# A change to a kernel

A Trainium2 kernel in Tile. Each change is traced through the code before it is run; then its result is given, and at the end why.

## The inputs

The reference program's inputs, by name, type and shape:

~~~text
x: float32 [16, 512, 512]
ctx_768: float32 [16, 120, 384]
g_xattn: float32 [1]
g_ffn: float32 [1]
L0_xattn_Wq: float32 [512, 512]
L0_xattn_bq: float32 [512]
L0_xattn_Wk: float32 [384, 512]
L0_xattn_bk: float32 [512]
L0_xattn_Wv: float32 [384, 512]
L0_xattn_bv: float32 [512]
L0_xattn_Wo: float32 [512, 512]
L0_xattn_bo: float32 [512]
L0_ffn_weight_q: int8 [512, 512]
L0_ffn_weight_scale: float32 [512]
L0_ffn_bias: float32 [512]
~~~

## The kernel

This version passes the check below.

~~~python
from contextlib import ExitStack
import concourse.bass as bass
import concourse.tile as tile
from concourse import mybir, bass_isa
from concourse.masks import make_identity
from concourse._compat import with_exitstack
FP = mybir.dt.float32
HP = mybir.dt.float16
I8 = mybir.dt.int8
I32 = mybir.dt.int32
AF = mybir.ActivationFunctionType
ALU = mybir.AluOpType
AX = mybir.AxisListType
PSUM = bass.MemoryType.PSUM
B, S, D, DC, KV = 16, 512, 512, 384, 120
NS = S // 128
NJ = 4
NG = 4
CQ = D // 128
CK = DC // 128
MAGIC = 12582912.0
PERIOD = 43.0
PBUFS = 4
XBUFS = 4
QSBUFS = 4
XQ_SHARED = False
MSH = 2.0 ** -15
EXPMASK = 0x7F800000
@with_exitstack
def flamingo(ctx, tc, x, y, g_x, g_f, Wq, bq, Wk, bk, Wv, bv, Wo, bo, w8, wsc, fb, out):
    nc = tc.nc
    act, dve, pool, pe, sp = nc.scalar, nc.vector, nc.gpsimd, nc.tensor, nc.sync
    cp = ctx.enter_context(tc.tile_pool(name="const", bufs=1))
    xp = ctx.enter_context(tc.tile_pool(name="xp", bufs=XBUFS))
    fp = ctx.enter_context(tc.tile_pool(name="fp", bufs=2))
    ffp = ctx.enter_context(tc.tile_pool(name="ffp", bufs=4))
    hp = ctx.enter_context(tc.tile_pool(name="hp", bufs=1))
    qsp = ctx.enter_context(tc.tile_pool(name="qsp", bufs=QSBUFS))
    pp = ctx.enter_context(tc.tile_pool(name="pp", bufs=PBUFS))
    op = ctx.enter_context(tc.tile_pool(name="op", bufs=4))
    sm = ctx.enter_context(tc.tile_pool(name="sm", bufs=3))
    ps_s = ctx.enter_context(tc.tile_pool(name="ps_s", bufs=2, space=PSUM))
    ps_o = ctx.enter_context(tc.tile_pool(name="ps_o", bufs=1, space=PSUM))
    ps_g = ctx.enter_context(tc.tile_pool(name="ps_g", bufs=2, space=PSUM))
    x_v = x.rearrange("b (p s) d -> b p s d", s=NS)
    o_v = out.rearrange("b (p s) d -> b p s d", s=NS)
    xt = {}
    def load_x(b):
        xt[b] = xp.tile([128, NS, D], FP, tag="x", name=f"x{b}")
        sp.dma_start(out=xt[b], in_=x_v[b])
    load_x(0)
    wf_q = [pp.tile([128, 2, D], FP, tag="P", name=f"wfq{i}") for i in range(2)]
    for i in range(2):
        act.dma_start(out=wf_q[i], in_=Wq[256 * i : 256 * i + 256, :].rearrange("(c p) n -> p c n", p=128))
    bias3 = cp.tile([128, 3, NJ], FP)
    for i, v in enumerate((bq, bk, bv)):
        act.dma_start(out=bias3[:, i, :], in_=v.rearrange("(j p) -> p j", p=128))
    gates = cp.tile([128, 2], FP)
    act.dma_start(out=gates[:, 0:1], in_=g_x.partition_broadcast(128))
    act.dma_start(out=gates[:, 1:2], in_=g_f.partition_broadcast(128))
    tg = cp.tile([128, 2], FP)
    act.activation(tg, gates, AF.Tanh)
    mhalf = cp.tile([128, NS], FP)
    pool.memset(mhalf, -0.5)
    magic = cp.tile([128, 1], FP)
    pool.memset(magic, MAGIC)
    ident = cp.tile([128, 128], HP)
    make_identity(nc, ident)
    sel = cp.tile([KV, NG, 32], FP)
    pool.memset(sel, 0.0)
    for g in range(NG):
        pool.memset(sel[:, g].rearrange("p (a b) -> p a b", b=NG)[:, :, g : g + 1], 1.0)
    ks = [cp.tile([97, NG, NJ, KV], HP, name=f"ks{i}") for i in range(2)]
    kd = cp.tile([128, NJ, NG, KV], HP)
    pool.memset(kd, 0.0)
    yhl = cp.tile([128, 2, DC], HP)
    for i in range(2):
        pool.memset(ks[i][96:97], -(2.0 ** 15))
    pool.memset(yhl, 0.0)
    stat = cp.tile([128, 8], FP)
    sall = cp.tile([128, 8], FP)
    part = cp.tile([128, 8], FP)
    def amax(dst, src, ax):
        dve.tensor_reduce(dst, src, ax, ALU.max, apply_absolute_value=True)
    for i in range(2):
        amax(part[:, i : i + 1], wf_q[i], AX.XY)
    dve.tensor_tensor(stat[:, 0:1], part[:, 0:1], part[:, 1:2], ALU.max)
    amax(stat[:, 1:2], bias3[:, 0, :], AX.X)
    pool.partition_all_reduce(sall[:, 0:2], stat[:, 0:2], 128, bass_isa.ReduceOp.max)
    def pow2(dst, src):
        dve.tensor_scalar(dst, src, 1e-12, None, ALU.max)
        dve.tensor_single_scalar(dst.bitcast(I32), dst.bitcast(I32), EXPMASK, ALU.bitwise_and)
    tq = cp.tile([128, 1], FP)
    dve.scalar_tensor_tensor(tq, sall[:, 1:2], 1.0 / 512, sall[:, 0:1], ALU.mult, ALU.add)
    p_q = cp.tile([128, 1], FP)
    pow2(p_q, tq)
    s_q = cp.tile([128, 1], FP)
    dve.reciprocal(s_q, p_q)
    dve.tensor_scalar(s_q, s_q, 8.0, None, ALU.mult)
    bq4 = cp.tile([128, NJ], FP)
    dve.tensor_scalar(bq4, bias3[:, 0, :], s_q, 4.0, ALU.mult, ALU.mult)
    w_q = cp.tile([128, 2, CQ, D], HP)
    w_k = cp.tile([128, 2, CK, D], HP)
    w_v = cp.tile([128, 2, CK, D], HP)
    w_o = cp.tile([128, 2, CQ, D], HP)
    def split(wt, c0, n, src, s):
        act.activation(wt[:, 0, c0 : c0 + n, :], src, AF.Copy, scale=s)
        dve.scalar_tensor_tensor(
            wt[:, 1, c0 : c0 + n, :], src, s, wt[:, 0, c0 : c0 + n, :], ALU.mult, ALU.subtract
        )
    for i in range(2):
        split(w_q, 2 * i, 2, wf_q[i], s_q)
    y_f = y.rearrange("b k d -> (b k d)").rearrange("(p f) -> p f", p=128)
    NYF = B * KV * DC // 128
    yp = cp.tile([128, 6], FP)
    for i in range(6):
        yt = qsp.tile([128, NYF // 6], FP, tag="qs", name=f"ys{i}")
        sp.dma_start(out=yt, in_=y_f[:, i * (NYF // 6) : (i + 1) * (NYF // 6)])
        amax(yp[:, i : i + 1], yt, AX.X)
    amax(stat[:, 7:8], yp, AX.X)
    def load_k(w, nm):
        ts = [pp.tile([128, 2, D], FP, tag="P", name=f"wf{nm}{i}") for i in range(2)]
        act.dma_start(out=ts[0], in_=w[0:256, :].rearrange("(c p) n -> p c n", p=128))
        act.dma_start(out=ts[1][:, 0:1, :], in_=w[256:384, :].rearrange("(c p) n -> p c n", p=128))
        return ts
    wf_k = load_k(Wk, "k")
    wf_v = load_k(Wv, "v")
    for i, ts in ((2, wf_k), (4, wf_v)):
        amax(part[:, i : i + 1], ts[0], AX.XY)
        amax(part[:, i + 1 : i + 2], ts[1][:, 0, :], AX.X)
        dve.tensor_tensor(stat[:, i : i + 1], part[:, i : i + 1], part[:, i + 1 : i + 2], ALU.max)
    amax(stat[:, 3:4], bias3[:, 1, :], AX.X)
    amax(stat[:, 5:6], bias3[:, 2, :], AX.X)
    wf_o = [hp.tile([128, 2, D], FP, tag=t, name=f"wfo{i}") for i, t in enumerate(("oh", "ol"))]
    for j in range(NJ):
        for i in range(2):
            act.dma_start(
                out=wf_o[i][32 * j : 32 * j + 32],
                in_=Wo[128 * j + 64 * i : 128 * j + 64 * i + 64, :].rearrange("(g d) n -> d g n", d=32),
            )
    for i in range(2):
        amax(part[:, i : i + 1], wf_o[i], AX.XY)
    dve.tensor_tensor(stat[:, 6:7], part[:, 0:1], part[:, 1:2], ALU.max)
    pool.partition_all_reduce(sall[:, 2:8], stat[:, 2:8], 128, bass_isa.ReduceOp.max)
    pv = cp.tile([128, 6], FP)
    dve.tensor_scalar(pv[:, 0:1], sall[:, 2:3], 1e-12, None, ALU.max)
    dve.tensor_scalar(pv[:, 1:2], sall[:, 4:5], 1e-12, None, ALU.max)
    dve.tensor_scalar(pv[:, 2:4], sall[:, 6:8], 1e-12, None, ALU.max)
    ay = cp.tile([128, 1], FP)
    dve.tensor_scalar(ay, sall[:, 7:8], float(DC), None, ALU.mult)
    dve.scalar_tensor_tensor(pv[:, 4:5], sall[:, 2:3], ay, sall[:, 3:4], ALU.mult, ALU.add)
    dve.scalar_tensor_tensor(pv[:, 5:6], sall[:, 4:5], ay, sall[:, 5:6], ALU.mult, ALU.add)
    pow2(pv, pv)
    iv = cp.tile([128, 6], FP)
    dve.reciprocal(iv, pv)
    s8 = cp.tile([128, 4], FP)
    dve.tensor_scalar(s8, iv[:, 0:4], 8.0, None, ALU.mult)
    s_y = s8[:, 3:4]
    py64 = cp.tile([128, 1], FP)
    dve.tensor_scalar(py64, pv[:, 3:4], 1.0 / 64, None, ALU.mult)
    s_k = cp.tile([128, 1], FP)
    dve.tensor_scalar(s_k, iv[:, 4:5], 2.0 ** 9, None, ALU.mult)
    c_k = cp.tile([128, 1], FP)
    dve.scalar_tensor_tensor(c_k, pv[:, 0:1], py64, s_k, ALU.mult, ALU.mult)
    c_v = cp.tile([128, 1], FP)
    dve.tensor_tensor(c_v, pv[:, 1:2], py64, ALU.mult)
    bks = cp.tile([128, NJ], FP)
    dve.tensor_scalar(bks, bias3[:, 1, :], s_k, None, ALU.mult)
    s_o = cp.tile([128, 1], FP)
    dve.tensor_scalar(s_o, iv[:, 5:6], 2.0 ** 13, None, ALU.mult)
    c_o = cp.tile([128, 1], FP)
    dve.scalar_tensor_tensor(c_o, pv[:, 5:6], 2.0 ** -16, pv[:, 2:3], ALU.mult, ALU.mult)
    dve.tensor_tensor(c_o, c_o, tg[:, 0:1], ALU.mult)
    e_s = cp.tile([128, 1], FP)
    dve.scalar_tensor_tensor(e_s, pv[:, 4:5], (32.0 ** -0.5) / (32.0 * 512.0), p_q, ALU.mult, ALU.mult)
    split(w_k, 0, 2, wf_k[0], s8[:, 0:1])
    split(w_k, 2, 1, wf_k[1][:, 0:1, :], s8[:, 0:1])
    split(w_v, 0, 2, wf_v[0], s8[:, 1:2])
    split(w_v, 2, 1, wf_v[1][:, 0:1, :], s8[:, 1:2])
    for i in range(2):
        split(w_o, 2 * i, 2, wf_o[i], s8[:, 2:3])
    bvb = cp.tile([KV, D], FP)
    act.dma_start(out=bvb, in_=bv.partition_broadcast(KV))
    bob = cp.tile([128, D], FP)
    act.dma_start(out=bob, in_=bo.partition_broadcast(128))
    wsg = cp.tile([128, D], FP)
    act.dma_start(out=wsg, in_=wsc.partition_broadcast(128))
    fbb = cp.tile([128, D], FP)
    act.dma_start(out=fbb, in_=fb.partition_broadcast(128))
    dve.tensor_scalar(bob, bob, tg[:, 0:1], None, ALU.mult)
    dve.tensor_scalar(wsg, wsg, tg[:, 1:2], None, ALU.mult)
    dve.tensor_scalar(fbb, fbb, tg[:, 1:2], None, ALU.mult)
    w8t = pp.tile([128, CQ * D // 4], I32, tag="P", name="w8t")
    act.dma_start(out=w8t.rearrange("p (c n) -> p c n", c=CQ), in_=w8.rearrange("(c p) n -> p c n", p=128))
    w8h = pp.tile([128, CQ * D], HP, tag="P", name="w8h")
    pool.tensor_copy(w8h, w8t.bitcast(I8))
    w_f = cp.tile([128, CQ * CQ, 128], HP)
    sp.dma_start_transpose(w_f, w8h)
    w_fv = w_f.rearrange("p (o i) n -> p i o n", i=CQ)
    plan = []
    base = [0.0]
    def at(t, f, *args):
        plan.append((base[0] + t, len(plan), f, args))
    def rstd_of(mv, tagp):
        ve = sm.tile([128, NS], FP, tag=tagp + "ve", name="ve")
        pool.tensor_scalar(ve, mv[:, :, 1], 1e-5, None, ALU.add)
        r0 = sm.tile([128, NS], FP, tag=tagp + "r0", name="r0")
        pool.tensor_tensor(r0, ve, mhalf, ALU.pow)
        t = sm.tile([128, NS], FP, tag=tagp + "t", name="t")
        pool.tensor_tensor(t, r0, r0, ALU.mult)
        pool.tensor_tensor(t, t, ve, ALU.mult)
        pool.tensor_scalar(t, t, -0.5, 1.5, ALU.mult, ALU.add)
        return r0, t
    xT, V, QS, qhl, OT = {}, {}, {}, {}, {}
    def plan_A(b):
        box = {}
        def stats(s):
            if box.get("st") is None:
                box["st"] = sm.tile([128, NS, 6], FP, tag="st1", name="st1")
                box["mv"] = sm.tile([128, NS, 2], FP, tag="mv1", name="mv1")
            dve.bn_stats(box["st"][:, s, :], xt[b][:, s, :])
            dve.bn_aggr(box["mv"][:, s, :], box["st"][:, s, :])
        def scal1():
            box["rt"] = rstd_of(box["mv"], "a")
        def scal2():
            box["r4"] = sm.tile([128, NS], FP, tag="r4", name="r4")
            dve.scalar_tensor_tensor(box["r4"], box["rt"][0], 4.0, box["rt"][1], ALU.mult, ALU.mult)
        def norm(s):
            box["xf", s] = ffp.tile([128, D], FP, tag="f", name="xf")
            dve.tensor_scalar(
                box["xf", s], xt[b][:, s, :], box["mv"][:, s, 0:1], box["r4"][:, s : s + 1],
                ALU.subtract, ALU.mult,
            )
        def high(s):
            if box.get("xh") is None:
                box["xh"] = hp.tile([128, NS, D], HP, tag="xh", name="xh")
            act.activation(box["xh"][:, s, :], box["xf", s], AF.Copy)
        def low(s):
            if box.get("xl") is None:
                box["xl"] = hp.tile([128, NS, D], HP, tag="xl", name="xl")
            pool.tensor_tensor(box["xl"][:, s, :], box["xf", s], box["xh"][:, s, :], ALU.subtract)
        def addb(s):
            pool.tensor_tensor(xt[b][:, s, :], xt[b][:, s, :], bob, ALU.add)
        def tr(i):
            t = hp.tile([128, NS * CQ, 128], HP, tag=f"xT{i}", name=f"xT{i}")
            sp.dma_start_transpose(t, box[("xh", "xl")[i]].rearrange("p s d -> p (s d)"))
            xT[b, i] = t.rearrange("d (s c) p -> d c s p", c=CQ)
        if b:
            at(-60, load_x, b)
        for s in range(NS):
            at(-40 + 0.7 * s, stats, s)
        at(-37, scal1)
        at(-35.6, scal2)
        for s in range(NS):
            at(-35.4 + 1.6 * s, norm, s)
            at(-34.9 + 1.6 * s, high, s)
            at(-34.3 + 1.6 * s, low, s)
            at(-9 + 1.25 * s, addb, s)
        at(-28.9, tr, 0)
        at(-27.2, tr, 1)
    def plan_K(b):
        i = b % 2
        box = {}
        def ld():
            box["y"] = hp.tile([KV, DC], FP, tag="y", name="yt")
            sp.dma_start(out=box["y"], in_=y[b])
        def yhigh():
            act.activation(yhl[0:KV, 0, :], box["y"], AF.Copy, scale=s_y[0:KV])
        def ylow():
            dve.scalar_tensor_tensor(
                yhl[0:KV, 1, :], box["y"], s_y[0:KV], yhl[0:KV, 0, :], ALU.mult, ALU.subtract
            )
        def tr():
            box["yT"] = hp.tile([128, 2, CK, 128], HP, tag="yT", name="yT")
            sp.dma_start_transpose(
                box["yT"].rearrange("d h c p -> d (h c) p"), yhl.rearrange("p h d -> p (h d)")
            )
        def kproj():
            yT = box["yT"]
            pk = ps_g.tile([128, NJ, KV], FP, tag="g", name="pk")
            for j in range(NJ):
                n = 0
                for c in range(CK):
                    for (wi, yi) in ((0, 0), (0, 1), (1, 0)):
                        pe.matmul(
                            pk[:, j, :], w_k[:, wi, c, 128 * j : 128 * j + 128], yT[:, yi, c, 0:KV],
                            start=n == 0, stop=n == 3 * CK - 1,
                        )
                        n += 1
            box["pk"] = pk
        def kfull():
            box["kf"] = hp.tile([128, NJ, KV], FP, tag="kf", name="kf")
            dve.scalar_tensor_tensor(
                box["kf"], box["pk"], c_k, bks.unsqueeze(2).to_broadcast([128, NJ, KV]),
                ALU.mult, ALU.add,
            )
        def khigh():
            box["kh"] = hp.tile([128, NJ, KV], HP, tag="kh", name="kh")
            act.activation(box["kh"], box["kf"], AF.Copy)
        def klow():
            box["kl"] = hp.tile([128, NJ, KV], HP, tag="kl", name="kl")
            pool.tensor_tensor(box["kl"], box["kf"], box["kh"], ALU.subtract)
        def dkd(g):
            r = slice(32 * g, 32 * g + 32)
            sp.dma_start(out=kd[r, :, g, :], in_=box["kh"][r])
        def dks(g):
            r = slice(32 * g, 32 * g + 32)
            sp.dma_start(out=ks[i][0:32, g], in_=box["kh"][r])
            sp.dma_start(out=ks[i][32:64, g], in_=box["kh"][r])
            sp.dma_start(out=ks[i][64:96, g], in_=box["kl"][r])
        def vproj():
            yT = box["yT"]
            box["pv"] = pvv = ps_g.tile([KV, D], FP, tag="g", name="pvv")
            n = 0
            for c in range(CK):
                for (yi, wi) in ((0, 0), (0, 1), (1, 0)):
                    pe.matmul(
                        pvv, yT[:, yi, c, 0:KV], w_v[:, wi, c, :], start=n == 0, stop=n == 3 * CK - 1
                    )
                    n += 1
        def vfull():
            V[b] = fp.tile([KV, D], FP, tag="V", name="V")
            dve.scalar_tensor_tensor(V[b], box["pv"], c_v[0:KV], bvb, ALU.mult, ALU.add)
        at(-66, ld)
        at(-50, yhigh)
        at(-49.3, ylow)
        at(-48.5, tr)
        at(-40.5, kproj)
        at(-38.3, kfull)
        at(-37.6, khigh)
        at(-37, klow)
        for g in range(NG):
            at(-36.9 + 0.7 * g, dkd, g)
            at(-26 + 2 * g, dks, g)
        at(-7.0, vproj)
        at(-5.0, vfull)
    def plan_Q(b):
        box = {}
        def proj(j):
            box["p", j] = pq = ps_g.tile([128, S], FP, tag="g", name="pq")
            n = 0
            for c in range(CQ):
                for (wi, xi) in ((0, 0), (0, 1), (1, 0)):
                    pe.matmul(
                        pq.rearrange("p (s t) -> p s t", t=128),
                        w_q[:, wi, c, 128 * j : 128 * j + 128], xT[b, xi][:, c],
                        start=n == 0, stop=n == 3 * CQ - 1,
                    )
                    n += 1
        def high(j):
            if qhl.get(b) is None:
                qhl[b] = fp.tile([128, NJ, S], HP, tag="qh", name="qh")
            act.activation(qhl[b][:, j, :], box["p", j], AF.Identity, bias=bq4[:, j : j + 1])
        def low(j):
            if box.get("ql") is None:
                box["ql"] = hp.tile([128, NJ, S], HP, tag="xl", name="ql")
            dve.scalar_tensor_tensor(
                box["ql"][:, j, :], box["p", j], bq4[:, j : j + 1], qhl[b][:, j, :],
                ALU.add, ALU.subtract,
            )
        def stack(g):
            t = qsp.tile([97, NJ, S], HP, tag="qs", name=f"qs{b}_{g}")
            QS[b, g] = t
            r = slice(32 * g, 32 * g + 32)
            sp.dma_start(out=t[0:32], in_=qhl[b][r])
            sp.dma_start(out=t[32:64], in_=box["ql"][r])
            sp.dma_start(out=t[64:96], in_=qhl[b][r])
        def mx(j, s, n):
            if n == 2:
                pm = ps_s.tile([128, 2, 512], FP, tag="s", name="pm")
            else:
                pm = ps_g.tile([128, 1, 512], FP, tag="g", name="pm")
            box["m", j, s] = pm
            for k in range(n):
                pe.matmul(pm[:, k, 0 : NG * KV], qhl[b][:, j, 128 * (s + k) : 128 * (s + k) + 128],
                          kd[:, j], start=True, stop=True)
        def red(j, s, n):
            if box.get("M") is None:
                box["M"] = sm.tile([128, NS, NG, NJ], FP, tag="M", name="M")
            pm = box["m", j, s][:, :, 0 : NG * KV].rearrange("p s (g k) -> p s g k", k=KV)
            dve.tensor_reduce(box["M"][:, s : s + n, :, j], pm, AX.X, ALU.max)
        def mh():
            box["Mh"] = sm.tile([128, NS, NG * NJ], HP, tag="Mh", name="Mh")
            dve.tensor_scalar(box["Mh"], box["M"].rearrange("p s g j -> p s (g j)"), MSH, None, ALU.mult)
        def mt():
            box["pmt"] = pmt = ps_g.tile([16, S], FP, tag="g", name="pmt")
            for s in range(NS):
                pe.matmul(pmt[:, 128 * s : 128 * s + 128], box["Mh"][:, s, :], ident, start=True, stop=True)
        def me():
            box["mT"] = hp.tile([16, S], HP, tag="mT", name="mT")
            act.activation(box["mT"], box["pmt"], AF.Copy)
        def row(g):
            sp.dma_start(out=QS[b, g][96:97], in_=box["mT"][4 * g : 4 * g + 4, :])
        for j in range(NJ):
            t = -24.6 + 2.7 * j
            at(t, proj, j)
            at(t + 2.7, high, j)
            at(t + 3.3, low, j)
            n = 2 if j < 2 else 1
            for s in range(0, NS, n):
                at(-21 + 1.05 * (NS * j + s), mx, j, s, n)
                at(-20.65 + 1.05 * (NS * j + s), red, j, s, n)
        for g in range(NG):
            at(-13 + 2 * g, stack, g)
            at(-3.2 + 0.66 * g, row, g)
        at(-4.4, mh)
        at(-4.2, mt)
        at(-3.8, me)
    def plan_D(b):
        i = b % 2
        box = {}
        P = {}
        def sc(g, h):
            box["s", g, h] = pss = ps_s.tile([KV, 2, S], FP, tag="s", name="pss")
            for k in range(2):
                j = 2 * h + k
                pe.matmul(pss[:, k, :], ks[i][:, g, j, :], QS[b, g][:, j, :], start=True, stop=True)
        def ex(g, h):
            P[g, h] = pp.tile([KV, 2, S], FP, tag="P", name="P")
            act.activation(P[g, h], box["s", g, h], AF.Exp, scale=e_s[0:KV])
        def av(g):
            if box.get("den") is None:
                box["den"] = ps_o.tile([128, S], FP, tag="den", name="den")
            box["o"] = po = ps_o.tile([128, S], FP, tag="o", name="po")
            for j in range(NJ):
                r = slice(32 * j, 32 * j + 32)
                pe.matmul(po[r], V[b][:, 128 * j + 32 * g : 128 * j + 32 * g + 32],
                          P[g, j // 2][:, j % 2, :], start=True, stop=True, tile_position=(0, 32 * j))
            for j in range(NJ):
                r = slice(32 * j, 32 * j + 32)
                pe.matmul(box["den"][r], sel[:, g, :], P[g, j // 2][:, j % 2, :],
                          start=g == 0, stop=g == NG - 1, tile_position=(0, 32 * j))
        def ev(g):
            box["u", g] = op.tile([128, S], FP, tag="ou", name="ou")
            act.activation(box["u", g], box["o"], AF.Copy, scale=s_o)
        def rec():
            box["rc"] = hp.tile([128, S], FP, tag="rc", name="rc")
            dve.reciprocal(box["rc"], box["den"])
        def shuf(g):
            box["R", g] = ffp.tile([128, D], FP, tag="f", name="R")
            dve.stream_shuffle(box["R", g], box["rc"], [g] * 32)
        def mul(g):
            pool.tensor_tensor(box["u", g], box["u", g], box["R", g], ALU.mult)
        def high(g):
            if OT.get((b, 0)) is None:
                OT[b, 0] = hp.tile([128, NG, S], HP, tag="oh", name="oh")
            act.activation(OT[b, 0][:, g, :], box["u", g], AF.Copy)
        def low(g):
            if OT.get((b, 1)) is None:
                OT[b, 1] = hp.tile([128, NG, S], HP, tag="ol", name="ol")
            pool.tensor_tensor(OT[b, 1][:, g, :], box["u", g], OT[b, 0][:, g, :], ALU.subtract)
        for g in range(NG):
            for h in range(2):
                t = 1.5 + 2.05 * (2 * g + h)
                at(t, sc, g, h)
                at(t + 0.6, ex, g, h)
            at(t + 1.5, av, g)
            at(t + 3.5, ev, g)
            at(22.4 + 0.65 * g, shuf, g)
            tm = (23.0, 24.1, 26.4, 28.7)[g]
            at(tm, mul, g)
            at(tm + 1.3, high, g)
            at((25.3, 27.6, 29.9, 31.0)[g], low, g)
        at(19, rec)
    def plan_W(b):
        box = {}
        def wo(p, g):
            if g == 0:
                box["w", p] = ps_s.tile([128, 2, D], FP, tag="s", name="pw")
            for k in range(2):
                s = 2 * p + k
                for n, (oi, wi) in enumerate(((0, 0), (0, 1), (1, 0))):
                    pe.matmul(box["w", p][:, k, :], OT[b, oi][:, g, 128 * s : 128 * s + 128],
                              w_o[:, wi, g, :], start=g == 0 and n == 0, stop=g == NG - 1 and n == 2)
        def res(p):
            x1 = xt[b][:, 2 * p : 2 * p + 2, :]
            dve.scalar_tensor_tensor(x1, box["w", p], c_o, x1, ALU.mult, ALU.add)
        def st2(s):
            if box.get("st") is None:
                for k, n in (("st", 6), ("mv", 2)):
                    box[k] = sm.tile([128, NS, n], FP, tag=k + "2", name=k)
                for k in ("am", "nm"):
                    box[k] = sm.tile([128, NS], FP, tag=k, name=k)
            dve.bn_stats(box["st"][:, s, :], xt[b][:, s, :])
            dve.bn_aggr(box["mv"][:, s, :], box["st"][:, s, :])
        def neg(s):
            pool.tensor_scalar(box["nm"][:, s : s + 1], box["mv"][:, s, 0:1], -1.0, None, ALU.mult)
        def cen(s):
            if box.get("xc") is None:
                box["xc"] = hp.tile([128, NS, D], FP, tag="xc", name="xc")
            act.activation(box["xc"][:, s, :], xt[b][:, s, :], AF.Identity, bias=box["nm"][:, s : s + 1])
        def mxa(s):
            amax(box["am"][:, s : s + 1], box["xc"][:, s, :], AX.X)
        def addb(s):
            pool.tensor_tensor(xt[b][:, s, :], xt[b][:, s, :], fbb, ALU.add)
        def scal1():
            r0, t = rstd_of(box["mv"], "w")
            box["r"] = sm.tile([128, NS], FP, tag="r2", name="r2")
            pool.tensor_tensor(box["r"], r0, t, ALU.mult)
        def scal2():
            a = sm.tile([128, NS], FP, tag="a2", name="a2")
            dve.tensor_tensor(a, box["am"], box["r"], ALU.mult)
            dve.tensor_scalar(a, a, 1e-6, None, ALU.max)
            box["a"] = a
            ra = sm.tile([128, NS], FP, tag="ra", name="ra")
            dve.reciprocal(ra, a)
            box["qs"] = sm.tile([128, NS], FP, tag="qsc", name="qsc")
            dve.scalar_tensor_tensor(box["qs"], ra, 127.0, box["r"], ALU.mult, ALU.mult)
        def scal3():
            box["xs"] = sm.tile([128, NS], FP, tag="xs", name="xs")
            pool.tensor_scalar(box["xs"], box["a"], 1.0 / 127.0, None, ALU.mult)
        def quant(s):
            xc = box["xc"]
            act.activation(xc[:, s, :], xc[:, s, :], AF.Identity, bias=magic, scale=box["qs"][:, s : s + 1])
        def integ(s):
            if box.get("q") is None:
                box["q"] = hp.tile([128, NS, D], HP, tag="xT0" if XQ_SHARED else "xq", name="xq")
            dve.tensor_scalar(box["q"][:, s, :], box["xc"][:, s, :], MAGIC, None, ALU.subtract)
        def tr():
            box["T"] = hp.tile([128, NS * CQ, 128], HP, tag="xqT", name="xqT")
            sp.dma_start_transpose(box["T"], box["q"].rearrange("p s d -> p (s d)"))
        def ffn(s):
            box["f", s] = pf = ps_g.tile([128, D], FP, tag="g", name="pf")
            for c in range(CQ):
                pe.matmul(pf.rearrange("p (o n) -> p o n", n=128), box["T"][:, s * CQ + c, :],
                          w_fv[:, c], start=c == 0, stop=c == CQ - 1)
        def deq(s):
            box["t", s] = ffp.tile([128, D], FP, tag="f", name="t")
            dve.scalar_tensor_tensor(
                box["t", s], box["f", s], box["xs"][:, s : s + 1], wsg, ALU.mult, ALU.mult
            )
        def fin(s):
            pool.tensor_tensor(xt[b][:, s, :], xt[b][:, s, :], box["t", s], ALU.add)
        def store():
            sp.dma_start(out=o_v[b], in_=xt[b])
        for p in range(2):
            for g in range(NG):
                at(29 + 5.6 * p + 1.4 * g, wo, p, g)
            at(36 + 6.8 * p, res, p)
        for s in range(NS):
            t = 37.3 + 6.8 * (s // 2) + 0.7 * (s % 2)
            at(t, st2, s)
            at(t + 0.9, neg, s)
            at(t + 1.2, cen, s)
            at(t + 2.0, mxa, s)
            at(48.5 + 1.25 * s, addb, s)
            at(48.4 + 0.72 * s, quant, s)
            at(49.2 + 0.72 * s, integ, s)
            at(56.5 + 1.7 * s, ffn, s)
            at(57.5 + 1.7 * s, deq, s)
            at(58.3 + 1.7 * s, fin, s)
        at(46.0, scal1)
        at(47.6, scal2)
        at(48.2, scal3)
        at(52.2, tr)
        at(66, store)
    for b in range(B):
        base[0] = PERIOD * b
        for p in (plan_A, plan_K, plan_Q, plan_D, plan_W):
            p(b)
    for _, _, f, args in sorted(plan, key=lambda p: p[:2]):
        f(*args)
_INS = [
    "x", "ctx_768", "g_xattn", "g_ffn", "L0_xattn_Wq", "L0_xattn_bq", "L0_xattn_Wk", "L0_xattn_bk",
    "L0_xattn_Wv", "L0_xattn_bv", "L0_xattn_Wo", "L0_xattn_bo", "L0_ffn_weight_q",
    "L0_ffn_weight_scale", "L0_ffn_bias",
]
def build(nc, args):
    with tile.TileContext(nc) as tc, tc.manual_schedule():
        flamingo(tc, *args)
def kernel(**inputs):
    import numpy as _np
    import concourse.bacc as _bacc
    from concourse.bass_utils import run_bass_kernel_spmd as _run
    nc = _bacc.Bacc("TRN2", target_bir_lowering=False, num_devices=1)
    arrays, args = {}, []
    for name in _INS:
        a = _np.ascontiguousarray(inputs[name])
        if a.dtype.itemsize == 1:
            a = a.view(_np.int32)
        arrays[f"in_{name}_dram"] = a
        args.append(
            nc.dram_tensor(f"in_{name}_dram", a.shape, mybir.dt.from_np(a.dtype), kind="ExternalInput").ap()
        )
    args.append(nc.dram_tensor("out_0_dram", (B, S, D), FP, kind="ExternalOutput").ap())
    build(nc, args)
    r = _run(nc, [arrays], core_ids=[0])
    return r.results[0]["out_0_dram"]
~~~

## The check

Each version is built for the chip and then run in the instruction-level simulator with its race detector on. The run must end, and the outputs must be finite and agree with the reference within bounds. A version can fail by a data race, a semaphore race, a deadlock, NaN or inf, wrong values, a read of memory that it has not written, or a refusal by the build. The simulator fills memory that was never written with NaN and refuses most reads of bytes that still belong to an earlier tile. Tile gives a tile its slot at its first write; tiles of one tag take their slots in the order in which the code first writes them, while other ready work may be reordered; a deadlock over slots is found when the kernel is built.

## Change 1, to the kernel above

~~~diff
--- before.py
+++ after.py
@@ -45,162 +45,218 @@
     x_v = x.rearrange("b (p s) d -> b p s d", s=NS)
     o_v = out.rearrange("b (p s) d -> b p s d", s=NS)
     xt = {}
-    def load_x(b):
-        xt[b] = xp.tile([128, NS, D], FP, tag="x", name=f"x{b}")
-        sp.dma_start(out=xt[b], in_=x_v[b])
-    load_x(0)
-    wf_q = [pp.tile([128, 2, D], FP, tag="P", name=f"wfq{i}") for i in range(2)]
-    for i in range(2):
-        act.dma_start(out=wf_q[i], in_=Wq[256 * i : 256 * i + 256, :].rearrange("(c p) n -> p c n", p=128))
+    plan = []
+    base = [0.0]
+    def at(t, f, *args):
+        plan.append((base[0] + t, len(plan), f, args))
     bias3 = cp.tile([128, 3, NJ], FP)
-    for i, v in enumerate((bq, bk, bv)):
-        act.dma_start(out=bias3[:, i, :], in_=v.rearrange("(j p) -> p j", p=128))
     gates = cp.tile([128, 2], FP)
-    act.dma_start(out=gates[:, 0:1], in_=g_x.partition_broadcast(128))
-    act.dma_start(out=gates[:, 1:2], in_=g_f.partition_broadcast(128))
     tg = cp.tile([128, 2], FP)
-    act.activation(tg, gates, AF.Tanh)
     mhalf = cp.tile([128, NS], FP)
-    pool.memset(mhalf, -0.5)
     magic = cp.tile([128, 1], FP)
-    pool.memset(magic, MAGIC)
     ident = cp.tile([128, 128], HP)
-    make_identity(nc, ident)
     sel = cp.tile([KV, NG, 32], FP)
-    pool.memset(sel, 0.0)
-    for g in range(NG):
-        pool.memset(sel[:, g].rearrange("p (a b) -> p a b", b=NG)[:, :, g : g + 1], 1.0)
     ks = [cp.tile([97, NG, NJ, KV], HP, name=f"ks{i}") for i in range(2)]
     kd = cp.tile([128, NJ, NG, KV], HP)
-    pool.memset(kd, 0.0)
     yhl = cp.tile([128, 2, DC], HP)
-    for i in range(2):
-        pool.memset(ks[i][96:97], -(2.0 ** 15))
-    pool.memset(yhl, 0.0)
+    part = cp.tile([128, 16], FP)
     stat = cp.tile([128, 8], FP)
     sall = cp.tile([128, 8], FP)
-    part = cp.tile([128, 8], FP)
-    def amax(dst, src, ax):
-        dve.tensor_reduce(dst, src, ax, ALU.max, apply_absolute_value=True)
-    for i in range(2):
-        amax(part[:, i : i + 1], wf_q[i], AX.XY)
-    dve.tensor_tensor(stat[:, 0:1], part[:, 0:1], part[:, 1:2], ALU.max)
-    amax(stat[:, 1:2], bias3[:, 0, :], AX.X)
-    pool.partition_all_reduce(sall[:, 0:2], stat[:, 0:2], 128, bass_isa.ReduceOp.max)
-    def pow2(dst, src):
-        dve.tensor_scalar(dst, src, 1e-12, None, ALU.max)
-        dve.tensor_single_scalar(dst.bitcast(I32), dst.bitcast(I32), EXPMASK, ALU.bitwise_and)
-    tq = cp.tile([128, 1], FP)
-    dve.scalar_tensor_tensor(tq, sall[:, 1:2], 1.0 / 512, sall[:, 0:1], ALU.mult, ALU.add)
     p_q = cp.tile([128, 1], FP)
-    pow2(p_q, tq)
     s_q = cp.tile([128, 1], FP)
-    dve.reciprocal(s_q, p_q)
-    dve.tensor_scalar(s_q, s_q, 8.0, None, ALU.mult)
     bq4 = cp.tile([128, NJ], FP)
-    dve.tensor_scalar(bq4, bias3[:, 0, :], s_q, 4.0, ALU.mult, ALU.mult)
+    pv = cp.tile([128, 6], FP)
+    iv = cp.tile([128, 6], FP)
+    s8 = cp.tile([128, 4], FP)
+    ay = cp.tile([128, 1], FP)
+    py64 = cp.tile([128, 1], FP)
+    s_k = cp.tile([128, 1], FP)
+    c_k = cp.tile([128, 1], FP)
+    c_v = cp.tile([128, 1], FP)
+    bks = cp.tile([128, NJ], FP)
+    s_o = cp.tile([128, 1], FP)
+    c_o = cp.tile([128, 1], FP)
+    e_s = cp.tile([128, 1], FP)
     w_q = cp.tile([128, 2, CQ, D], HP)
     w_k = cp.tile([128, 2, CK, D], HP)
     w_v = cp.tile([128, 2, CK, D], HP)
     w_o = cp.tile([128, 2, CQ, D], HP)
-    def split(wt, c0, n, src, s):
-        act.activation(wt[:, 0, c0 : c0 + n, :], src, AF.Copy, scale=s)
-        dve.scalar_tensor_tensor(
-            wt[:, 1, c0 : c0 + n, :], src, s, wt[:, 0, c0 : c0 + n, :], ALU.mult, ALU.subtract
-        )
-    for i in range(2):
-        split(w_q, 2 * i, 2, wf_q[i], s_q)
-    y_f = y.rearrange("b k d -> (b k d)").rearrange("(p f) -> p f", p=128)
-    NYF = B * KV * DC // 128
-    yp = cp.tile([128, 6], FP)
-    for i in range(6):
-        yt = qsp.tile([128, NYF // 6], FP, tag="qs", name=f"ys{i}")
-        sp.dma_start(out=yt, in_=y_f[:, i * (NYF // 6) : (i + 1) * (NYF // 6)])
-        amax(yp[:, i : i + 1], yt, AX.X)
-    amax(stat[:, 7:8], yp, AX.X)
-    def load_k(w, nm):
-        ts = [pp.tile([128, 2, D], FP, tag="P", name=f"wf{nm}{i}") for i in range(2)]
-        act.dma_start(out=ts[0], in_=w[0:256, :].rearrange("(c p) n -> p c n", p=128))
-        act.dma_start(out=ts[1][:, 0:1, :], in_=w[256:384, :].rearrange("(c p) n -> p c n", p=128))
-        return ts
-    wf_k = load_k(Wk, "k")
-    wf_v = load_k(Wv, "v")
-    for i, ts in ((2, wf_k), (4, wf_v)):
-        amax(part[:, i : i + 1], ts[0], AX.XY)
-        amax(part[:, i + 1 : i + 2], ts[1][:, 0, :], AX.X)
-        dve.tensor_tensor(stat[:, i : i + 1], part[:, i : i + 1], part[:, i + 1 : i + 2], ALU.max)
-    amax(stat[:, 3:4], bias3[:, 1, :], AX.X)
-    amax(stat[:, 5:6], bias3[:, 2, :], AX.X)
-    wf_o = [hp.tile([128, 2, D], FP, tag=t, name=f"wfo{i}") for i, t in enumerate(("oh", "ol"))]
-    for j in range(NJ):
+    w_f = cp.tile([128, CQ * CQ, 128], HP)
+    w_fv = w_f.rearrange("p (o i) n -> p i o n", i=CQ)
+    bvb = cp.tile([KV, D], FP)
+    bob = cp.tile([128, D], FP)
+    wsg = cp.tile([128, D], FP)
+    fbb = cp.tile([128, D], FP)
+    s_y = s8[:, 3:4]
+    def load_x(b):
+        xt[b] = xp.tile([128, NS, D], FP, tag="x", name=f"x{b}")
+        sp.dma_start(out=xt[b], in_=x_v[b])
+    def amax(dst, src, ax):
+        dve.tensor_reduce(dst, src, ax, ALU.max, apply_absolute_value=True)
+    def pow2(dst, src):
+        dve.tensor_scalar(dst, src, 1e-12, None, ALU.max)
+        dve.tensor_single_scalar(dst.bitcast(I32), dst.bitcast(I32), EXPMASK, ALU.bitwise_and)
+    def plan_S():
+        wf = {}
+        y_f = y.rearrange("b k d -> (b k d)").rearrange("(p f) -> p f", p=128)
+        NYF = B * KV * DC // 128 // 6
+        src = {"q": Wq, "k": Wk, "v": Wv}
+        dst = {"q": w_q, "k": w_k, "v": w_v, "o": w_o}
+        nch = {"q": CQ, "k": CK, "v": CK, "o": CQ}
+        scl = {"q": s_q, "k": s8[:, 0:1], "v": s8[:, 1:2], "o": s8[:, 2:3]}
+        col = {"q": 0, "k": 2, "v": 4, "o": 6}
+        def consts():
+            pool.memset(mhalf, -0.5)
+            pool.memset(magic, MAGIC)
+            make_identity(nc, ident)
+            pool.memset(sel, 0.0)
+            for g in range(NG):
+                pool.memset(sel[:, g].rearrange("p (a b) -> p a b", b=NG)[:, :, g : g + 1], 1.0)
+            pool.memset(yhl, 0.0)
+            pool.memset(kd, 0.0)
+        def krow(i):
+            pool.memset(ks[i][96:97], -(2.0 ** 15))
+        def ld(w, i):
+            n = min(2, nch[w] - 2 * i)
+            if w == "o":
+                wf[w, i] = hp.tile([128, 2, D], FP, tag=("oh", "ol")[i], name=f"wf{w}{i}")
+                for j in range(NJ):
+                    act.dma_start(
+                        out=wf[w, i][32 * j : 32 * j + 32],
+                        in_=Wo[128 * j + 64 * i : 128 * j + 64 * i + 64, :].rearrange("(g d) n -> d g n", d=32),
+                    )
+            else:
+                wf[w, i] = pp.tile([128, 2, D], FP, tag="P", name=f"wf{w}{i}")
+                act.dma_start(
+                    out=wf[w, i][:, 0:n, :],
+                    in_=src[w][256 * i : 256 * i + 128 * n, :].rearrange("(c p) n -> p c n", p=128),
+                )
+        def mx(w, i):
+            n = min(2, nch[w] - 2 * i)
+            amax(part[:, col[w] + i : col[w] + i + 1], wf[w, i][:, 0:n, :], AX.XY)
+        def hi(w, i):
+            n = min(2, nch[w] - 2 * i)
+            act.activation(dst[w][:, 0, 2 * i : 2 * i + n, :], wf[w, i][:, 0:n, :], AF.Copy, scale=scl[w])
+        def lo(w, i):
+            n = min(2, nch[w] - 2 * i)
+            dve.scalar_tensor_tensor(
+                dst[w][:, 1, 2 * i : 2 * i + n, :], wf[w, i][:, 0:n, :], scl[w],
+                dst[w][:, 0, 2 * i : 2 * i + n, :], ALU.mult, ALU.subtract,
+            )
+        def ldb():
+            for i, v in enumerate((bq, bk, bv)):
+                act.dma_start(out=bias3[:, i, :], in_=v.rearrange("(j p) -> p j", p=128))
+        def ldg():
+            act.dma_start(out=gates[:, 0:1], in_=g_x.partition_broadcast(128))
+            act.dma_start(out=gates[:, 1:2], in_=g_f.partition_broadcast(128))
+        def ldrow(dst, v, n):
+            act.dma_start(out=dst, in_=v.partition_broadcast(n))
+        def gate():
+            act.activation(tg, gates, AF.Tanh)
+        def statq():
+            amax(stat[:, 1:2], bias3[:, 0, :], AX.X)
+            dve.tensor_tensor(stat[:, 0:1], part[:, 0:1], part[:, 1:2], ALU.max)
+        def allq():
+            pool.partition_all_reduce(sall[:, 0:2], stat[:, 0:2], 128, bass_isa.ReduceOp.max)
+        def scaleq():
+            dve.scalar_tensor_tensor(p_q, sall[:, 1:2], 1.0 / 512, sall[:, 0:1], ALU.mult, ALU.add)
+            pow2(p_q, p_q)
+            dve.reciprocal(s_q, p_q)
+            dve.tensor_scalar(s_q, s_q, 8.0, None, ALU.mult)
+            dve.tensor_scalar(bq4, bias3[:, 0, :], s_q, 4.0, ALU.mult, ALU.mult)
+        def ldy(i):
+            wf["y", i] = qsp.tile([128, NYF], FP, tag="qs", name=f"ys{i}")
+            sp.dma_start(out=wf["y", i], in_=y_f[:, i * NYF : (i + 1) * NYF])
+        def mxy(i):
+            amax(part[:, 10 + i : 11 + i], wf["y", i], AX.X)
+        def stats():
+            amax(stat[:, 3:4], bias3[:, 1, :], AX.X)
+            amax(stat[:, 5:6], bias3[:, 2, :], AX.X)
+            for w in "kvo":
+                c = col[w]
+                dve.tensor_tensor(stat[:, c : c + 1], part[:, c : c + 1], part[:, c + 1 : c + 2], ALU.max)
+            amax(stat[:, 7:8], part[:, 10:16], AX.X)
+        def alls():
+            pool.partition_all_reduce(sall[:, 2:8], stat[:, 2:8], 128, bass_isa.ReduceOp.max)
+        def scales():
+            dve.tensor_scalar(ay, sall[:, 7:8], float(DC), None, ALU.mult)
+            dve.tensor_copy(pv[:, 0:1], sall[:, 2:3])
+            dve.tensor_copy(pv[:, 1:2], sall[:, 4:5])
+            dve.tensor_copy(pv[:, 2:4], sall[:, 6:8])
+            dve.scalar_tensor_tensor(pv[:, 4:5], sall[:, 2:3], ay, sall[:, 3:4], ALU.mult, ALU.add)
+            dve.scalar_tensor_tensor(pv[:, 5:6], sall[:, 4:5], ay, sall[:, 5:6], ALU.mult, ALU.add)
+            pow2(pv, pv)
+            dve.reciprocal(iv, pv)
+            dve.tensor_scalar(s8, iv[:, 0:4], 8.0, None, ALU.mult)
+            dve.tensor_scalar(py64, pv[:, 3:4], 1.0 / 64, None, ALU.mult)
+            dve.tensor_scalar(s_k, iv[:, 4:5], 2.0 ** 9, None, ALU.mult)
+            dve.scalar_tensor_tensor(c_k, pv[:, 0:1], py64, s_k, ALU.mult, ALU.mult)
+            dve.tensor_scalar(bks, bias3[:, 1, :], s_k, None, ALU.mult)
+        def scales2():
+            dve.tensor_tensor(c_v, pv[:, 1:2], py64, ALU.mult)
+            dve.tensor_scalar(s_o, iv[:, 5:6], 2.0 ** 13, None, ALU.mult)
+            dve.scalar_tensor_tensor(
+                e_s, pv[:, 4:5], (32.0 ** -0.5) / (32.0 * 512.0), p_q, ALU.mult, ALU.mult
+            )
+            dve.scalar_tensor_tensor(c_o, pv[:, 5:6], 2.0 ** -16, pv[:, 2:3], ALU.mult, ALU.mult)
+            dve.tensor_tensor(c_o, c_o, tg[:, 0:1], ALU.mult)
+        def gated(dst, i):
+            dve.tensor_scalar(dst, dst, tg[:, i : i + 1], None, ALU.mult)
+        def ldf():
+            wf["f"] = pp.tile([128, CQ * D // 4], I32, tag="P", name="w8t")
+            act.dma_start(
+                out=wf["f"].rearrange("p (c n) -> p c n", c=CQ), in_=w8.rearrange("(c p) n -> p c n", p=128)
+            )
+        def castf():
+            wf["h"] = pp.tile([128, CQ * D], HP, tag="P", name="w8h")
+            pool.tensor_copy(wf["h"], wf["f"].bitcast(I8))
+        def trf():
+            sp.dma_start_transpose(w_f, wf["h"])
+        t = -86
+        at(t, load_x, 0)
+        at(t, ld, "q", 0)
+        at(t + 0.7, ld, "q", 1)
+        at(t + 0.7, consts)
+        at(t + 1.3, ldb)
+        at(t + 3, ldg)
+        at(t + 4, gate)
+        for i in range(6):
+            at(t + 1 + 1.7 * i, ldy, i)
+            at(t + 11 + 1.7 * i, mxy, i)
         for i in range(2):
-            act.dma_start(
-                out=wf_o[i][32 * j : 32 * j + 32],
-                in_=Wo[128 * j + 64 * i : 128 * j + 64 * i + 64, :].rearrange("(g d) n -> d g n", d=32),
-            )
-    for i in range(2):
-        amax(part[:, i : i + 1], wf_o[i], AX.XY)
-    dve.tensor_tensor(stat[:, 6:7], part[:, 0:1], part[:, 1:2], ALU.max)
-    pool.partition_all_reduce(sall[:, 2:8], stat[:, 2:8], 128, bass_isa.ReduceOp.max)
-    pv = cp.tile([128, 6], FP)
-    dve.tensor_scalar(pv[:, 0:1], sall[:, 2:3], 1e-12, None, ALU.max)
-    dve.tensor_scalar(pv[:, 1:2], sall[:, 4:5], 1e-12, None, ALU.max)
-    dve.tensor_scalar(pv[:, 2:4], sall[:, 6:8], 1e-12, None, ALU.max)
-    ay = cp.tile([128, 1], FP)
-    dve.tensor_scalar(ay, sall[:, 7:8], float(DC), None, ALU.mult)
-    dve.scalar_tensor_tensor(pv[:, 4:5], sall[:, 2:3], ay, sall[:, 3:4], ALU.mult, ALU.add)
-    dve.scalar_tensor_tensor(pv[:, 5:6], sall[:, 4:5], ay, sall[:, 5:6], ALU.mult, ALU.add)
-    pow2(pv, pv)
-    iv = cp.tile([128, 6], FP)
-    dve.reciprocal(iv, pv)
-    s8 = cp.tile([128, 4], FP)
-    dve.tensor_scalar(s8, iv[:, 0:4], 8.0, None, ALU.mult)
-    s_y = s8[:, 3:4]
-    py64 = cp.tile([128, 1], FP)
-    dve.tensor_scalar(py64, pv[:, 3:4], 1.0 / 64, None, ALU.mult)
-    s_k = cp.tile([128, 1], FP)
-    dve.tensor_scalar(s_k, iv[:, 4:5], 2.0 ** 9, None, ALU.mult)
-    c_k = cp.tile([128, 1], FP)
-    dve.scalar_tensor_tensor(c_k, pv[:, 0:1], py64, s_k, ALU.mult, ALU.mult)
-    c_v = cp.tile([128, 1], FP)
-    dve.tensor_tensor(c_v, pv[:, 1:2], py64, ALU.mult)
-    bks = cp.tile([128, NJ], FP)
-    dve.tensor_scalar(bks, bias3[:, 1, :], s_k, None, ALU.mult)
-    s_o = cp.tile([128, 1], FP)
-    dve.tensor_scalar(s_o, iv[:, 5:6], 2.0 ** 13, None, ALU.mult)
-    c_o = cp.tile([128, 1], FP)
-    dve.scalar_tensor_tensor(c_o, pv[:, 5:6], 2.0 ** -16, pv[:, 2:3], ALU.mult, ALU.mult)
-    dve.tensor_tensor(c_o, c_o, tg[:, 0:1], ALU.mult)
-    e_s = cp.tile([128, 1], FP)
-    dve.scalar_tensor_tensor(e_s, pv[:, 4:5], (32.0 ** -0.5) / (32.0 * 512.0), p_q, ALU.mult, ALU.mult)
-    split(w_k, 0, 2, wf_k[0], s8[:, 0:1])
-    split(w_k, 2, 1, wf_k[1][:, 0:1, :], s8[:, 0:1])
-    split(w_v, 0, 2, wf_v[0], s8[:, 1:2])
-    split(w_v, 2, 1, wf_v[1][:, 0:1, :], s8[:, 1:2])
-    for i in range(2):
-        split(w_o, 2 * i, 2, wf_o[i], s8[:, 2:3])
-    bvb = cp.tile([KV, D], FP)
-    act.dma_start(out=bvb, in_=bv.partition_broadcast(KV))
-    bob = cp.tile([128, D], FP)
-    act.dma_start(out=bob, in_=bo.partition_broadcast(128))
-    wsg = cp.tile([128, D], FP)
-    act.dma_start(out=wsg, in_=wsc.partition_broadcast(128))
-    fbb = cp.tile([128, D], FP)
-    act.dma_start(out=fbb, in_=fb.partition_broadcast(128))
-    dve.tensor_scalar(bob, bob, tg[:, 0:1], None, ALU.mult)
-    dve.tensor_scalar(wsg, wsg, tg[:, 1:2], None, ALU.mult)
-    dve.tensor_scalar(fbb, fbb, tg[:, 1:2], None, ALU.mult)
-    w8t = pp.tile([128, CQ * D // 4], I32, tag="P", name="w8t")
-    act.dma_start(out=w8t.rearrange("p (c n) -> p c n", c=CQ), in_=w8.rearrange("(c p) n -> p c n", p=128))
-    w8h = pp.tile([128, CQ * D], HP, tag="P", name="w8h")
-    pool.tensor_copy(w8h, w8t.bitcast(I8))
-    w_f = cp.tile([128, CQ * CQ, 128], HP)
-    sp.dma_start_transpose(w_f, w8h)
-    w_fv = w_f.rearrange("p (o i) n -> p i o n", i=CQ)
-    plan = []
-    base = [0.0]
-    def at(t, f, *args):
-        plan.append((base[0] + t, len(plan), f, args))
+            at(t + 4.5 + i, ld, "k", i)
+            at(t + 7.5 + i, mx, "q", i)
+            at(t + 14.1 + i, hi, "q", i)
+            at(t + 15.2 + i, lo, "q", i)
+            at(t + 17.5 + 1.2 * i, mx, "k", i)
+            at(t + 16.5 + i, ld, "v", i)
+            at(t + 21.4 + 1.2 * i, mx, "v", i)
+            at(t + 17.7 + i, ld, "o", i)
+            at(t + 23.5 + 1.2 * i, mx, "o", i)
+            at(t + 30 + i, hi, "k", i)
+            at(t + 30.8 + i, lo, "k", i)
+            at(t + 34 + i, hi, "v", i)
+            at(t + 34.8 + i, lo, "v", i)
+            at(t + 40 + i, hi, "o", i)
+            at(t + 40.8 + i, lo, "o", i)
+            at(t + 6 + 2 * i, krow, i)
+        at(t + 10, statq)
+        at(t + 10.5, allq)
+        at(t + 12, scaleq)
+        at(t + 25.5, stats)
+        at(t + 26.5, alls)
+        at(t + 27.5, scales)
+        at(t + 31.5, scales2)
+        at(t + 20, ldrow, bvb, bv, KV)
+        at(t + 20.7, ldrow, bob, bo, 128)
+        at(t + 21.4, ldrow, wsg, wsc, 128)
+        at(t + 22, ldrow, fbb, fb, 128)
+        at(t + 36, gated, bob, 0)
+        at(t + 37, gated, wsg, 1)
+        at(t + 38, gated, fbb, 1)
+        at(t + 35, ldf)
+        at(t + 42, castf)
+        at(t + 50, trf)
     def rstd_of(mv, tagp):
         ve = sm.tile([128, NS], FP, tag=tagp + "ve", name="ve")
         pool.tensor_scalar(ve, mv[:, :, 1], 1e-5, None, ALU.add)
@@ -554,6 +610,7 @@
         at(48.2, scal3)
         at(52.2, tr)
         at(66, store)
+    plan_S()
     for b in range(B):
         base[0] = PERIOD * b
         for p in (plan_A, plan_K, plan_Q, plan_D, plan_W):
~~~

### Trace

1. Hunks, in order.
 - `plan`, `base`, `at` move above the setup. `load_x(0)` and the `wf_q` loads leave straight-line code.
 - Const tiles are declared in one block. `part` grows from 8 to 16 columns; `tq` and `yp` vanish.
 - `plan_S` holds the whole setup as timed closures: tags "P" (q, k, v, `w8t`, `w8h`), "qs" (`ys0`..`ys5`), "oh"/"ol" (`wfo0`, `wfo1`), "x" (`x0`).
 - The first clamp into `pv` becomes `tensor_copy`; `c_v`, `s_o`, `e_s`, `c_o` move to `scales2`.
 - `plan_S()` is called before the batch loop, with `base[0]` still 0.0 and `t = -86`.

2. Names. Is any old name gone that later code reads? `tq` was read only by `pow2(p_q, tq)`, and `yp` only by its own amax; both readers are rewritten. `s_y = s8[:, 3:4]` is a view taken before `s8` is written, read in `yhigh` at -50. `scales` writes `s8` at -58.5. The parameters named `dst` in `ldrow` and `gated` shadow the dictionary only there; `hi` and `lo` still see the dictionary. `w_fv` is likewise a view, written through `trf` at -36 and read by `ffn` from 56.5.

3. Column map of `part` and `stat`. `col` is q 0, k 2, v 4, o 6, so `mx` writes columns 0..7; `mxy` writes 10..15. Columns 8 and 9 are never written: does anything read them? `stats` reads 2..7 in pairs and `part[:, 10:16]`, `statq` reads 0 and 1. Nothing touches 8 or 9. `stat` columns: 0 and 1 by `statq`; 3, 5, then 2, 4, 6, then 7 by `stats`. All eight precede their all-reduce.

4. Chunk arithmetic. For k and v with i = 1, `min(2, 3 - 2)` gives n = 1: the load covers rows 256..383 into `[:, 0:1, :]`, and `mx`, `hi`, `lo` read the same `0:n`. The unwritten second half of that tile is not read. The destination slice is `2:3` of CK = 3. For q and o, n = 2 both times. The reduction over XY on [128, 1, 512] gives the same maximum as the old X reduction.

5. Values. `scales` drops the clamp before the mask, but `pow2(pv, pv)` opens with `dve.tensor_scalar(dst, src, 1e-12, None, ALU.max)` on all six columns, and columns 4 and 5 come from `sall`, as before. `pow2(p_q, p_q)` works on the same three-operand sum. Constants are unchanged: 2^9, 2^13, 2^-16, 1/64. The numbers match the old ones.

6. Write before first read, by plan time.
 - q: `ld` -86 and -85.3, `mx` -78.5 and -77.5, `ldb` -84.7, `statq` -76, `allq` -75.5, `scaleq` -74, `hi` -71.9 and -70.9, `lo` -70.8 and -69.8, `proj` -24.6.
 - k, v, o maxima: -68.5/-67.3, -64.6/-63.4, -62.5/-61.3; the last `mxy` is -66.5; `stats` -60.5, `alls` -59.5, `scales` -58.5.
 - `w_k` is complete at -54.2 and read at -40.5; `w_v` at -50.2, read at -7; `w_o` at -44.2, read at 29.
 - `scales2` -54.5, with `gate` -82 before it; `c_v` is read at -5, `e_s` at 2.1, `s_o` at 7.05.
 - `bob` loaded -65.3, scaled -50, read -9. `wsg` and `fbb` follow at -49 and -48. `bvb` loaded -66.
 - `consts` -85.3 writes `mhalf`, `magic`, `ident`, `sel`, `yhl`, `kd`; `krow` writes row 96 at -80 and -78.
 - `x0` is loaded at -86; `stats` of batch 0 is at -40, and `plan_A` skips its load for b = 0.
 No consumer precedes its producer.

7. Tag "P", four slots. First writes: q0, q1, k0, k1, then v0 at -69.5 takes q0's slot (last use `lo` -70.8), v1 at -68.5 takes q1's (-69.8). `w8t` at -51 takes k0's (-55.2), `w8h` at -44 takes k1's (-54.2). The first `P` of `ex` at 2.1 comes after `lo` of v at -51.2. Each last reader comes earlier in the code than the next writer. At -51 there is a tie between `hi("v", 1)` and `ldf`; the list index places `hi` first, and neither waits on the other.

8. Tag "qs", four slots, six tiles. `ldy` runs at -85, -83.3, -81.6, -79.9, -78.2, -76.5; `mxy` runs at -75, -73.3, -71.6, -69.9, -68.2, -66.5. So `ys4` is first written at -78.2, when its slot holder `ys0` is last read only at -75, later in the code. Is that a cycle? The load of `ys4` sits on the SP queue and waits for `mxy(0)` on the vector engine. Before `mxy(0)` on that engine stand `mx("q", 0)`, `mx("q", 1)` and `statq`. They need only the act-queue loads of Wq and of the biases, and the act stream up to there holds `ld`, `ldb`, `ldg`, `gate` and the k loads, none needing the data of an SP transfer. `mxy(0)` itself needs `ys0`, issued before `ys4` on SP.

9. The same for `ys5`: it needs `mxy(1)` at -73.3, behind `scaleq` at -74. `scaleq` needs `allq` on gpsimd, which follows `consts` and `krow` and needs `statq`. None of these touches SP work behind `ys5`. What stands behind it on SP is the batch 0 `ld` of `y` at -66, needed first by `yhigh` at -50. Thus no edge returns. Slots are given at first write and ready work on another engine may go ahead, so the vector work can be placed while SP holds. Only a strict whole-program order would jam here; the body of `manual_schedule` is not printed.

10. Tags "oh"/"ol", one slot each: `wfo0` is written at -68.3 and read last at -45.2; `OT` is first written at 24.3. Both shapes are 4096 bytes per partition. The four 32-partition loads fill all 128 partitions before `mx("o", 0)`. "qs" tiles of batch 0 start at -13, after the last `mxy`.

11. Operands and neighbours. gpsimd gets only SBUF operands in `plan_S`, as the Trainium skill's PSUM page demands; PSUM is not touched. The transposes `trf` (-36), K `tr` (-48.5) and A `tr` (-28.9) are all issued from SP, a single stream under the DMA page's definition, so its rule against two transposing streams is not met. Constant space changes by a few tens of bytes: `part` gains 32 while `tq` and `yp` go.

12. Weighing. Values, columns and producer order all hold. The riskiest new access is the write of `ys4` at -78.2, ahead in code of `amax(part[:, 10 + i : 11 + i], wf["y", i], AX.X)` for i = 0. That line runs on another engine, with no dependence on the stalled load or on what stands behind it, and it frees the slot. A build that refused to reorder across engines would deadlock there, which is the leftover risk. The forecast is a pass.

Verdict before the run: it passes the check (chance of passing: 76 in 100).

### Result

The version passed the check.

## Why change 1 passed

A near version read memory that it had not written, or went out of bounds:

~~~text
RuntimeError: Attempt to read data for sbuf tensor w_k_123 (id: 36) accessed memory that's uninitialized
~~~

From that version to this one:

~~~diff
--- before.py
+++ after.py
@@ -213,5 +213,5 @@
         def trf():
             sp.dma_start_transpose(w_f, wf["h"])
-        t = -60
+        t = -86
         at(t, load_x, 0)
         at(t, ld, "q", 0)
~~~

The whole setup now takes its place in the sorted plan from one number, `t = -86`. The easiest break is that offset against batch 0's fixed times. `hi` for k runs at -56 and -55 and `lo` at -55.2 and -54.2, while `kproj` first reads `w_k` at -40.5, leaving 13.7 units. `scales` at -58.5 precedes `yhigh` at -50, the first reader of `s8` outside the setup. The tile `w_k` therefore holds both halves before any matmul reads it.

The near version has `t = -60`, so `hi` for k falls at -30 and -29, after `kproj` at -40.5. Its message names `w_k_123` as uninitialized, which fits that inversion; the reader, `kproj`, is likely, since the message names no instruction. With -60 `scales` would also fall at -32.5, after `yhigh`; why `w_k` is the one reported is not shown.

The deciding rule comes from the code: `sorted(plan, key=lambda p: p[:2])` issues closures by time, and a read can depend only on a write already issued. Whether the chip itself is sound beyond that is not run. The shared tags hold too: each reused "P" slot's last reader precedes its next writer, and `ys4`, issued before `mxy(0)`, waits on work that does not depend on it.

The trace in hindsight. Step 6 decided it, listing `w_k` complete at -54.2 against its read at -40.5, with the other tables likewise before their readers. Step 12 called the `ys4` write the riskiest access, whereas the near version shows the offset against batch 0 to be the place that breaks. The result settles the doubt of steps 9 and 12: the build accepts `ys4` and `ys5` written, in code order, ahead of the `mxy` calls that free their slots. That closure had rested on `manual_schedule`, whose body is not printed.

To carry over. When straight-line setup is moved into a time-sorted plan, compute each table's last write time from the offset and compare it with the earliest reader in the first batch, here `w_k` against `kproj` and `s8` against `yhigh`.
